# A change to a kernel

A Trainium2 kernel in raw Bass. Each change is traced through the code before it is run; then its result is given, and at the end why.

## The inputs

From the reference program:

~~~python
kernel_name = 'mk_adaln_attn_ffn_d1_seqx_r8_0cfcb1'
~~~

The reference program's inputs, by name, type and shape:

~~~text
x: float32 [8, 128, 128]
cond_1024: float32 [8, 128]
L0_cond_Wx: float32 [128, 128]
L0_cond_Wh: float32 [128, 128]
L0_cond_b: float32 [128]
L0_attn_latent_w: float32 [128, 36]
L0_attn_latent_b: float32 [36]
L0_attn_Wd_w: float32 [16, 128, 36]
L0_attn_Wd_b: float32 [16, 36]
L0_attn_out_w: float32 [576, 128]
L0_attn_out_b: float32 [128]
L0_cond2_conv_b: float32 [128]
L0_cond2_Wp: float32 [128, 128]
L0_cond2_bp: float32 [128]
L0_cond2_Ws: float32 [128, 64]
L0_cond2_bs: float32 [64]
L0_cond2_A_log: float32 [64]
L0_cond2_dt_log: float32 [64]
L0_cond2_Wo: float32 [64, 128]
L0_cond2_bo: float32 [128]
L0_ffn_Wqkv: float32 [6, 128, 3072]
L0_ffn_q_scale: float32 [6, 64]
L0_ffn_k_scale: float32 [6, 64]
L0_ffn_Wo: float32 [6, 1024, 128]
L0_ffn_ln_g: float32 [6, 128]
L0_ffn_ln_b: float32 [6, 128]
L0_ffn_W1: float32 [6, 128, 682]
L0_ffn_b1: float32 [6, 682]
L0_ffn_W2: float32 [6, 341, 128]
L0_ffn_b2: float32 [6, 128]
~~~

## The kernel

This version passes the check below. Parts that the changes do not touch are left out, as marked.

~~~python
from contextlib import ExitStack
import concourse.bass as bass
import numpy as np
from concourse import mybir
ALU = mybir.AluOpType
ACT = mybir.ActivationFunctionType
AX_X = mybir.AxisListType.X
F32 = mybir.dt.float32
BF16 = mybir.dt.bfloat16
F32R = mybir.dt.float32r
I32 = mybir.dt.int32
P = 128
NB = 8
T = 128
D = 128
MASKED = -1e30
AH, AL = 16, 36
ODD = 64
SN = 64
DEPTH, FH, FD, WIN = 6, 16, 64, 32
INNER = FH * FD
FI = 341
# ... lines 23 to 29 stand in the diff
TANH_N = (-2.76076847742355e-16, 2.00018790482477e-13, -8.60467152213735e-11, 5.12229709037114e-08,
          1.48572235717979e-05, 6.37261928875436e-04, 4.89352455891786e-03)
TANH_Q = (1.19825839466702e-06, 1.18534705686654e-04, 2.26843463243900e-03, 4.89352518554385e-03)
# ... lines 33 to 35 left out
REST_BANKS_H, REST_BANKS_X = (2, 3), (4, 6)
# ... lines 37 to 42 left out
def constants():
    half = np.arange(0, FD, 2, dtype=np.float32)
    inv_freq = (1.0 / 10000.0 ** (half / FD)).astype(np.float32)
    t = np.arange(T, dtype=np.float32)
    freqs = t[:, None] * inv_freq[None, :]
    base = ((half + 0.4 * FD) / (1.4 * FD)).astype(np.float32)
    power = (t - T // 2) / np.float32(WIN // 2)
# ... lines 50 to 56 stand in the diff
    window = np.where((i < j) | (i > j + WIN), MASKED, 0.0)
    shift = (j == i + 1).astype(np.float32)
    return {
# ... lines 60 to 69 left out
def heads_of(tile, n, d=FD):
    return tile.rearrange("p (h d) -> p h d", d=d)
def program(nc, A, out):
    ctx = ExitStack()
    with ctx:
        def sb(name, shape, dt=F32):
            return ctx.enter_context(nc.sbuf_tensor(name, shape, dt))
        def sem(name):
            return ctx.enter_context(nc.semaphore(name))
        bank = ctx.enter_context(nc.psum_tensor("bank", [P, 8, BANK], F32))
# ... lines 80 to 109 left out
        w1 = sb("w1", [D, 2, 2 * FI])
        b1 = sb("b1", [P, 2, 2 * FI])
# ... lines 112 to 115 left out
        qk_scale = sb("qk_scale", [P, 2, DEPTH, FD])
        rope_l = sb("rope_l", [P, DEPTH, 4, FD])
# ... lines 118 to 120 left out
        X = sb("X", [P, NB, D])
# ... lines 122 to 124 left out
        prob = sb("prob", [P, FH * T])
        probT = sb("probT", [P, FH, T])
        att = sb("att", [P, INNER])
        attT = sb("attT", [P, 8, T])
        qT = sb("qT", [P, 8, T])
# ... lines 130 to 136 stand in the diff
        x1T = sb("x1T", [D, 2, NB - 1 + T])
        gate_z = sb("gate_z", [SN, NB * T + 2])
        gate_zb = gate_z[:, 0:NB * T].rearrange("p (b t) -> p b t", t=T)
# ... lines 140 to 150 left out
        ss = sb("ss", [P, 4, 8])
        rs = sb("rs", [P, 4, 8])
        halfs = sb("halfs", [P, 8])
        eps = sb("eps", [P, 1])
        warm = sb("warm", [P, 2])
        qk = sb("qk", [P, 4, BANK])
        xm = sb("xm", [P, 2, D])
# ... lines 158 to 162 left out
        xnT = sb("xnT", [D, T])
# ... lines 164 to 171 left out
        def own(which, *shape):
            size, at = int(np.prod(shape)), own_at[which]
# ... lines 174 to 215 left out
        ring = nc.dram_tensor('diag_ring', (RING, P, 2, NB, D), F32, kind='Internal').ap()
# ... lines 217 to 223 left out
        pool_up = sem("pool_up")
# ... lines 225 to 290 left out
        warm_ready = sem("warm_ready")
        xs_ready = sem("xs_ready")
        xT_ready = sem("xT_ready")
        xsT_ready = sem("xsT_ready")
        qkv_ready = sem("qkv_ready")
        sq_ready = sem("sq_ready")
# ... lines 297 to 318 stand in the diff
        sh_ready = sem("sh_ready")
        st_link = sem("st_link")
        var_ready = sem("var_ready")
# ... lines 322 to 324 left out
        xnT_copied = sem("xnT_copied")
        hg_ready = sem("hg_ready")
# ... lines 327 to 333 left out
        x_ready = sem("x_ready")
# ... lines 335 to 348 left out
        def value(eng, x):
            return x if isinstance(x, int) else eng.snap(x)
        def place(eng, unit):
            return value(eng, unit % NB), value(eng, unit // NB), value(eng, (unit // NB) % 2)
        def one(tile, n):
            return tile[:, n] if isinstance(n, int) else tile[:, bass.ds(n, 1)].rearrange(
                "p a n -> p (a n)")
# ... lines 356 to 360 left out
        def _(sp):
# ... lines 362 to 371 left out
            for n, name in enumerate(("L0_ffn_q_scale", "L0_ffn_k_scale")):
                sp.dma_start(qk_scale[:, n].rearrange("p l d -> p (l d)"),
                             over_rows(A[name].rearrange("l d -> (l d)"), DEPTH * FD)).then_inc(in_const, 16)
# ... lines 375 to 410 left out
            def send_diagonals_x(step, slot):
                for d in range(2):
                    src = x_part[d][:, step, :] if isinstance(step, int) else x_part[d][:, bass.ds(step, 1), :].rearrange(
                        "p a n -> p (a n)")
                    dst = bass.AP(ring.tensor, (slot * P * 2 + d) * NB * D, [[2 * NB * D + 1, P], [D, NB], [1, 1]])
# ... lines 416 to 454 left out
            for layer in range(2, DEPTH):
                sp.wait_ge(in_w, LAYER_LOADS * layer)
                sp.wait_ge(x_ready, NB * layer)
# ... lines 458 to 462 left out
        def _(pool):
# ... lines 464 to 486 left out
            pool.memset(latb[:], 0.0)
            pool.memset(kv_aug[:], 1.0).then_inc(pool_up, 1)
            pool.wait_ge(in_const, IN_CONST)
# ... lines 490 to 496 stand in the diff
            pool.memset(xsT[:], 0.0)
            pool.memset(decay[:], 1.0).then_inc(pool_up, 1)
            pool.wait_ge(pool_up, 2)
            pool.memset(decay[:, :, 0:1], 0.0)
            for layer in range(DEPTH):
                for n in range(2):
                    pool.tensor_tensor(rope_l[:, layer, 2 * n:2 * n + 2, :], rope[:, 2 * n:2 * n + 2, :],
                                       qk_scale[:, n, layer, :].unsqueeze(1).to_broadcast([P, 2, FD]), ALU.mult)
            pool.wait_ge(cond_ready, 1)
            for k in range(NB):
                pool.tensor_scalar(conv_w[:, k, :], wp[:], condT[:, k:k + 1], None, ALU.mult)
            def triangle(n, src, half, done):
                rows = slice(4 * half, 4 * half + 4)
                pool.tensor_tensor(tri[n][:, rows, :], upto[:].unsqueeze(1).to_broadcast([P, 4, D]),
                                   src[:, rows].unsqueeze(2).to_broadcast([P, 4, D]), ALU.mult).then_inc(done, 1)
            def place_sums_x(half, count):
# ... lines 513 to 515 left out
                pool.tensor_tensor(adds[1][:, rows, :, 1], src,
                                   offset[:, 0:1].unsqueeze(2).to_broadcast([P, 4, D]), ALU.add)
                pool.tensor_scalar(adds[1][:, rows, 0:D - 1, 2], src[:, :, 0:D - 1], -1.0, OFFSET, ALU.mult, ALU.add).then_inc(
                    sum_placed[1], 1)
            def diagonal(n, d, half, values, done):
                rows = slice(4 * half, 4 * half + 4)
                pool.tensor_tensor(diag[n][:, d, rows, :], eye[:].unsqueeze(1).to_broadcast([P, 4, D]),
                                   values.unsqueeze(2).to_broadcast([P, 4, D]), ALU.mult).then_inc(done, 1)
            def minus_h(count):
                pool.wait_ge(guess_placed, count)
                pool.tensor_tensor(adds[0][:, 0:4, 0:D - 1, 2], adds[0][:, 0:4, 0:D - 1, 1],
                                   signs[:, 1:2].unsqueeze(2).to_broadcast([P, 4, D - 1]), ALU.mult).then_inc(minus_placed[0], 1)
# ... lines 528 to 530 left out
            pool.tensor_scalar(minus_eye, eye[:], -1.0, None, ALU.mult).then_inc(rnn_const, 1)
# ... lines 532 to 538 left out
            with pool.Fori(0, T) as t:
                this, two = value(pool, t + 1), value(pool, 2 * t)
# ... lines 541 to 560 left out
            pool.tensor_tensor(x_tok[:], x_tok[:], outb[:].unsqueeze(1).to_broadcast([P, NB, D]),
                               ALU.add).then_inc(pool_up, 1)
            def keep(i, par, new, mid, old, ahead):
                if mid:
                    pool.wait_ge(a_x1, value(pool, i))
                    pool.tensor_copy(one(X1, value(pool, i - 1)), x1s[:, 1 - par, :]).then_inc(a_kept, 1)
            slots(pool, NB, 3, keep)
            def slot(i, par, new, score, mid, old, ahead):
                def link(ins, semaphore, count):
# ... lines 570 to 589 stand in the diff
                def norm():
                    half = place(pool, i - 2)[2]
                    pool.wait_ge(var_ready, i - 1)
                    link(pool.tensor_tensor(rstd[:, 0:1], mv[:, 1:2], eps[:], ALU.add), ln_link, i - 1)
# ... lines 594 to 603 stand in the diff
        @block.scalar
        def _(act):
            act.wait_ge(xT_pe, 2)
            act.copy(xT[:, 0:T, 4:8].rearrange("c t b -> c b t"), heads_of(bank[:, 1, :], 4, T)).then_inc(xT_sb, 1)
            act.wait_ge(bp_pe, 1)
            act.activation(bpc[:], bank[:, 3, 0:1], ACT.Identity, bias=bp[:], scale=1.0).then_inc(bpc_ready, 1)
            def lower_h():
                for n in range(4, 8):
                    ins = act.activation(diag[0][:, 1, n, :], eye[:], ACT.Copy, scale=part[:, 1, n:n + 1])
                ins.then_inc(diag_lower_h[1], 1)
            def triangle_mid():
                for n in (2, 3):
                    ins = act.activation(tri[0][:, n, :], upto[:], ACT.Copy, scale=h_now[:, n:n + 1])
                ins.then_inc(tri_h_mid, 1)
            def take_sums_x(half, count):
                sums_ = bank[:, SUM_BANKS_X[half], :]
                act.wait_ge(sum_ready[1], count)
                act.activation(guess_x[:, 4 * half:4 * half + 4, 1:], sums_.rearrange("p (n k) -> p n k", k=D),
                               ACT.Identity, bias=offset[:, 1:2], scale=1.0).then_inc(guessed, 1)
                act.activation(bank[:, REST_BANKS_X[half], :], sums_, ACT.Identity, bias=offset[:, 0:1],
                               scale=-1.0).then_inc(less_guess, 1)
            def place_guess_h(half, count):
                act.wait_ge(sum_ready[0], count)
                act.activation(adds[0][:, 4 * half:4 * half + 4, :, 1], bank[:, half, :].rearrange("p (n k) -> p n k", k=D),
                               ACT.Identity, bias=offset[:, 0:1], scale=1.0).then_inc(guess_placed, 1)
            def less_guess_of_h():
                act.activation(bank[:, REST_BANKS_H[1], :], bank[:, 1, :], ACT.Identity, bias=offset[:, 1:2],
                               scale=-1.0).then_inc(less_guess_h, 1)
            def place_minus_h():
                act.activation(adds[0][:, 4:8, 0:D - 1, 2],
                               bank[:, 1, :].rearrange("p (n k) -> p n k", k=D)[:, :, 0:D - 1], ACT.Identity,
                               bias=offset[:, 1:2], scale=-1.0).then_inc(minus_placed[1], 1)
# ... lines 636 to 654 left out
            with act.Fori(0, T) as t:
                this, two = value(act, t + 1), value(act, 2 * t)
# ... lines 657 to 675 left out
            def latent(i, par, new, mid, old, ahead):
                i = value(act, i)
                four = value(act, 4 * i)
                two = value(act, 2 * i)
                def exp(n, sub):
                    act.wait_ge(a_sub, sub)
                    act.activation(prob[:, 1024 * n:1024 * n + 1024], prob[:, 1024 * n:1024 * n + 1024], ACT.Exp,
                                   scale=float(D // AH) ** -0.5).then_inc(a_exp, 1)
                def probs(c):
                    act.wait_ge(a_pT, four + (c - 3))
                    act.copy(probT[:, 4 * c:4 * c + 4, :], heads_of(bank[:, 4 + c % 2, :], 4, T)).then_inc(a_pTe, 1)
                if new:
                    act.wait_ge(a_kv, i + 1)
                    act.activation(kvT[:, par, :], bank[0:ODD + AL, 7, 0:T], ACT.Identity, bias=latb[:],
                                   scale=1.0).then_inc(a_kvT, 1)
                if mid:
                    exp(1, two)
                if new:
                    act.wait_ge(a_kn, i + 1)
                    act.copy(kv_aug[:, par, 0:AL], bank[:, 7, T:T + AL]).then_inc(a_kna, 1)
# ... lines 696 to 698 left out
                if old:
                    act.wait_ge(a_x1T, i - 1)
                    act.copy(x1T[:, par, NB - 1:], bank[:, 1, 0:T]).then_inc(a_x1Te, 1)
# ... lines 702 to 706 left out
                if old:
# ... lines 708 to 711 left out
                    act.activation(one(gate_c, b), bank[SN:2 * SN, 0, 0:T], ACT.Tanh, bias=bpc[SN:2 * SN, :],
                                   scale=1.0).then_inc(g_pre, 1)
                if mid:
                    act.wait_ge(a_zT, two - 1)
                    act.copy(attT[:, 0:3, :], heads_of(bank[:, 4, 0:3 * T], 3, T)).then_inc(a_zTe, 1)
                    act.wait_ge(a_zT, two)
                    act.copy(attT[:, 3, :], bank[:, 5, 0:T])
                    act.copy(attT[0:64, 4, :], bank[0:64, 5, T:2 * T]).then_inc(a_zTe, 1)
# ... lines 720 to 725 left out
            act.activation(gate_e[:], gate_e[:], ACT.Exp, scale=-1.0).then_inc(g_a, 1)
            act.wait_ge(g_a, 2)
            act.activation(gate_e[:], gate_e[:], ACT.Ln, bias=1.0).then_inc(g_a, 1)
            def bring(unit, par):
                act.wait_ge(x_ready, unit + 1)
                act.copy(xs[:, par, :], one(X, place(act, unit)[0])).then_inc(xs_ready, 1)
            def shifted(unit, par):
                act.wait_ge(xT_ready, unit + 1)
                act.copy(xsT[0:64, par, :], bank[0:64, 4, 0:T])
                act.copy(xsT[64:128, par, 1:T], bank[64:128, 4, 0:T - 1]).then_inc(xsT_ready, 1)
            def slot(i, par, new, score, mid, old, ahead):
                i = value(act, i)
                four = value(act, 4 * i)
                two = value(act, 2 * i)
                def square(c):
                    act.wait_ge(qkv_ready, value(act, 6 * i) + (c + 1))
                    if c >= 2 or score:
                        act.wait_ge(ss_ready, four + (c - 1))
                    act.activation(sq[:, c % 2, :], bank[:, c % 2, :], ACT.Square).then_inc(sq_ready, 1)
# ... lines 745 to 769 stand in the diff
                    layer = place(act, i - 3)[1]
# ... lines 771 to 815 stand in the diff
            act.wait_ge(warm_ready, 1)
            slots(act, UNITS, 4, slot)
        @block.vector
        def _(dve):
# ... lines 820 to 822 left out
            dve.tensor_copy(xT[:, 0:T, 0:4].rearrange("c t b -> c b t"), heads_of(bank[:, 0, :], 4, T)).then_inc(xT_sb, 1)
# ... lines 824 to 833 left out
            for link in (2, 3):
                dve.memset(fix_keep[:, :, :, link:10:3], 1.0)
# ... lines 836 to 848 left out
            def open_step(this):
                dve.wait_ge(h_made, this)
                dve.tensor_copy(h_now[:], h_own).then_inc(h_static, 1)
                dve.tensor_tensor(tri[0][:, 0:2, :], upto[:].unsqueeze(1).to_broadcast([P, 2, D]),
                                  h_own[:, 0:2].unsqueeze(2).to_broadcast([P, 2, D]), ALU.mult).then_inc(tri_h_first, 1)
                n_u = upper(part[:, 0, :], h_own)
                after(n_u)
                dve.tensor_tensor(part[:, 1, :], h_own, part[:, 0, :], ALU.subtract).then_inc(split_h, 1)
            def difference_h(half, count):
                sums_ = bank[:, half, :].rearrange("p (n k) -> p n k", k=D)
                dst = bank[:, REST_BANKS_H[half], :].rearrange("p (n k) -> p n k", k=D)
# ... lines 860 to 862 left out
                dve.scalar_tensor_tensor(out=dst[:, :, 1:], in0=sums_[:, :, 0:D - 1], scalar=-OFFSET, in1=placed[:, :, 1:],
                                         op0=ALU.add, op1=ALU.subtract).then_inc(diff_ready, 1)
# ... lines 865 to 872 left out
            def tanh():
# ... lines 874 to 898 left out
                num, den = f_guess[:, :, 1, 3], f_guess[:, :, 2, 3]
# ... lines 900 to 952 left out
            with dve.Fori(0, T // UNROLL) as turn:
                count[0] = 0
                dve.sem_clear(rnn_op)
                for u in range(UNROLL):
                    t = UNROLL * turn + u
                    this, two = value(dve, t + 1), value(dve, 2 * t)
# ... lines 959 to 978 left out
            def maxima(n, ready, done_max, done_sub, count):
                scores = bank[:, 2:4, :].rearrange("p a (h t) -> p (a h) t", t=T)
                dve.wait_ge(ready, count + 1)
                dve.tensor_reduce(mx[:, n, :], scores, AX_X, ALU.max).then_inc(done_max, 1)
                dve.wait_ge(done_max, count + 1)
                dve.tensor_tensor(prob[:, 1024 * n:1024 * n + 1024].rearrange("p (h t) -> p h t", t=T), scores,
                                  mx[:, n, :].unsqueeze(2).to_broadcast([P, 8, T]), ALU.subtract).then_inc(done_sub, 1)
            def latent(i, par, new, mid, old, ahead):
                i = value(dve, i)
                if new:
                    for c in (0, 1):
                        dve.wait_ge(a_q, 2 * i + (c + 1))
                        dve.tensor_tensor(qT[0:ODD + AL, 4 * c:4 * c + 4, :], heads_of(bank[0:ODD + AL, c, :], 4, T),
                                          wdb[:, 4 * c:4 * c + 4].unsqueeze(2).to_broadcast([ODD + AL, 4, T]),
                                          ALU.add).then_inc(a_qT, 1)
                    maxima(0, a_s, a_mx, a_sub, 2 * i)
                if mid:
                    for c in (0, 1):
                        y = bank[:, 6 + c, 0:8 * (AL + 1)].rearrange("p (h d) -> p h d", d=AL + 1)
                        rd = rden[:, 8 * c:8 * c + 8]
                        dve.wait_ge(a_pv, 2 * i + (c - 1))
                        dve.reciprocal(rd, y[:, :, AL]).then_inc(a_rd, 1)
                        dve.wait_ge(a_rd, 2 * i + (c - 1))
                        dve.tensor_tensor(att[:, 8 * c * AL:8 * (c + 1) * AL].rearrange("p (h d) -> p h d", d=AL),
                                          y[:, :, 0:AL], rd.unsqueeze(2).to_broadcast([P, 8, AL]),
                                          ALU.mult).then_inc(a_norm, 1)
                if new:
                    maxima(1, a_s, a_mx, a_sub, 2 * i + 1)
                if mid:
# ... lines 1008 to 1011 left out
                    dve.tensor_tensor(x1s[:, 1 - par, :], bank[:, 6, 0:D], one(x_tok, j), ALU.add).then_inc(a_x1, 1)
            dve.wait_ge(in_att, IN_ATT)
            dve.wait_ge(pool_up, 3)
            slots(dve, NB, 3, latent)
            last = [0]
            def link(ins):
                last[0] += 1
                ins.then_inc(g_v, 1)
                dve.wait_ge(g_v, last[0])
            dve.wait_ge(g_a, 1)
            link(dve.tensor_scalar(gate_z[:], gate_z[:], 0.0, None, ALU.max))
            dve.wait_ge(g_a, 3)
            link(dve.tensor_tensor(gate_z[:], gate_z[:], gate_e[:], ALU.add))
            rate, dt = gate_z[:, NB * T:NB * T + 1], gate_z[:, NB * T + 1:NB * T + 2]
            link(dve.tensor_scalar(small[:, 0:1], rate, dt, None, ALU.mult))
            link(dve.tensor_scalar(small[:, 1:2], small[:, 0:1], -1.0, 1.0, ALU.mult, ALU.add))
            dve.tensor_scalar(decay[:], decay[:], small[:, 1:2], None, ALU.mult)
            flat_u = gate_u[:].rearrange("p b t -> p (b t)")
            link(dve.scalar_tensor_tensor(out=gate_e[:, 0:NB * T], in0=gate_z[:, 0:NB * T], scalar=dt, in1=flat_u,
                                          op0=ALU.mult, op1=ALU.mult))
            link(dve.tensor_tensor_scan(flat_u, decay[:].rearrange("p b t -> p (b t)"), gate_e[:, 0:NB * T], 0.0,
                                        ALU.mult, ALU.add))
            link(dve.tensor_tensor(gate_c[:], gate_c[:], gate_u[:], ALU.mult))
            dve.tensor_copy(small[:, 2:3], small[:, 1:2]).then_inc(g_y, 1)
            for c in (0, 1):
                dve.wait_ge(g_out, c + 1)
                dve.tensor_tensor(X[:, 4 * c:4 * c + 4, :], heads_of(bank[:, c, :], 4, D),
                                  bo2[:].unsqueeze(1).to_broadcast([P, 4, D]), ALU.add).then_inc(x_ready, NB // 2)
            def slot(i, par, new, score, mid, old, ahead):
                i = value(dve, i)
# ... lines 1042 to 1100 stand in the diff
                    both = value(dve, i - 1)
# ... lines 1102 to 1111 stand in the diff
                    dve.tensor_scalar(xn[:, 64:128], bank[:, 6, 0:64], mv[:, 0:1], rstd[:, 1:2], ALU.subtract,
                                      ALU.mult).then_inc(xn_ready, 1)
            slots(dve, UNITS, 4, slot)
            dve.wait_ge(a_kept, NB)
            dve.wait_ge(x_ready, NB + UNITS)
            dve.tensor_tensor(o_fin[:], X[:], X1[:], ALU.add).then_inc(fin_ready, 1)
        @block.tensor
        def _(pe):
# ... lines 1120 to 1127 left out
            def times(dst, n, w, d, a, b):
                return pe.matmul(dst, w_part[:, n, w], diag[n][:, d, a:b, :].rearrange("p n k -> p (n k)"),
# ... lines 1130 to 1142 left out
            def rests_x(half, count, landed):
                a, b = 4 * half, 4 * half + 4
                at = bank[:, REST_BANKS_X[half], :]
# ... lines 1146 to 1167 left out
            with pe.Fori(0, T) as t:
                this, two = value(pe, t + 1), value(pe, 2 * t)
# ... lines 1170 to 1198 left out
            def transposed(dst, src, cols, n, done):
                for m in range(n):
                    ins = pe.transpose(dst[:, m * T:(m + 1) * T], src[:, cols + m * P:cols + (m + 1) * P], eye[:])
                ins.then_inc(done, 1)
            def prob_block(h):
                return 1024 * (h // 8) + 512 * (h % 2) + P * (h % 8 // 2)
            def probs_transposed(c, done):
                for m in range(4):
                    at = prob_block(4 * c + m)
                    ins = pe.transpose(bank[:, 4 + c % 2, m * T:(m + 1) * T], prob[:, at:at + P], eye[:])
                ins.then_inc(done, 1)
# ... lines 1210 to 1212 left out
            def scores(n, q, k, width, done):
# ... lines 1214 to 1219 left out
            def latent(i, par, new, mid, old, ahead):
                later = not isinstance(i, int) or i >= 3
                i = value(pe, i)
                four = value(pe, 4 * i)
                two = value(pe, 2 * i)
                def probs(c):
                    pe.wait_ge(a_exp, two + (c // 2 - 1))
                    if c >= 2:
                        pe.wait_ge(a_pTe, four + (c - 5))
                    elif old:
                        pe.wait_ge(a_zTe, two + (c - 3))
                    probs_transposed(c, a_pT)
                def all_scores(n):
                    if n == 1 or mid:
                        pe.wait_ge(a_sub, two + n)
                    mask(0)
                    pe.wait_ge(a_qT, two + (n + 1))
                    scores(n, qT, lambda rows, m: kvT[rows, par, :], AL, a_s)
# ... lines 1238 to 1288 left out
                if mid:
                    pe.wait_ge(a_norm, two)
                    transposed(bank[:, 4, :], att, 0, 3, a_zT)
                    pe.transpose(bank[:, 5, 0:T], att[:, 384:512], eye[:])
                    pe.transpose(bank[0:64, 5, T:2 * T], att[:, 512:576], eye[:]).then_inc(a_zT, 1)
                if mid:
                    pe.wait_ge(a_zTe, two)
# ... lines 1296 to 1301 left out
            pe.wait_ge(pool_up, 3)
# ... lines 1303 to 1315 left out
            def turn(unit, par):
                pe.wait_ge(xs_ready, unit + 1)
                pe.transpose(bank[:, 4, 0:T], xs[:, par, :], eye[:]).then_inc(xT_ready, 1)
            def slot(i, par, new, score, mid, old, ahead):
                first = isinstance(i, int) and i <= 3
                i = value(pe, i)
                four = value(pe, 4 * i)
                two = value(pe, 2 * i)
                if new:
                    _, layer, half = place(pe, i)
                    pe.wait_ge(in_w, LAYER_LOADS * layer + LAYER_LOADS)
                    w = one(qkv_w, half)
                    pe.wait_ge(xsT_ready, i + 1)
                def project(c):
                    at = (0, INNER, BANK, INNER + BANK, 2 * INNER, 2 * INNER + BANK)[c]
                    if c >= 2:
                        pe.wait_ge(rot_ready, four + (c - 1))
                    elif score:
                        pe.wait_ge(v_ready, two + (c - 1))
                    pe.matmul(bank[:, c % 2, :], xsT[:, par, :], w[:, at:at + BANK], start=True,
# ... lines 1336 to 1396 stand in the diff
                        ins = pe.matmul(bank[:, 6, 0:D], attT[:, m, :], wo_j[:, :, m, :].rearrange("p a n -> p (a n)"),
                                        start=(m == 0), stop=(m == 7))
                    ins.then_inc(o_ready, 1)
# ... lines 1400 to 1411 left out
                if old:
                    half_k = place(pe, i - 3)[2]
                    w1_k, w2_k = one(w1, half_k), w2[:, bass.ds(half_k, 1)]
# ... lines 1415 to 1473 stand in the diff
_INS = ["x", "cond_1024", "L0_cond_Wx", "L0_cond_Wh", "L0_cond_b", "L0_attn_latent_w", "L0_attn_latent_b",
        "L0_attn_Wd_w", "L0_attn_Wd_b", "L0_attn_out_w", "L0_attn_out_b", "L0_cond2_conv_b", "L0_cond2_Wp",
        "L0_cond2_bp", "L0_cond2_Ws", "L0_cond2_bs", "L0_cond2_A_log", "L0_cond2_dt_log", "L0_cond2_Wo",
# ... lines 1477 to 1492 left out
~~~

## The check

Each version is built for the chip and then run in the instruction-level simulator with its race detector on. The run must end, and the outputs must be finite and agree with the reference within bounds. A version can fail by a data race, a semaphore race, a deadlock, NaN or inf, wrong values, a read of memory that it has not written, or a refusal by the build. The simulator fills memory that was never written with NaN and refuses most reads of bytes that still belong to an earlier tile.

## Change 1, to the kernel above

~~~diff
--- before.py
+++ after.py
@@ -23,7 +23,7 @@
 FI_CUTS = [(0, 128), (128, 256), (256, FI)]
 HALF = FD // 2
 UNITS = DEPTH * NB
-PV_CUTS = [(0, 6), (6, 11), (11, 16)]
+SCORE_SCALE = 8.0
 BANK = 512
 TANH_CLAMP = 7.99881172180175781
 SMALL_SQ = float(np.float32(0.0004) * np.float32(0.0004))
@@ -50,7 +50,7 @@
     scale = (base[None, :] ** power[:, None]).astype(np.float32)
     cos, sin = np.cos(freqs), np.sin(freqs)
     rot = [np.concatenate(a, 1) for a in (
-        (cos * scale, cos * scale), (sin * scale, -sin * scale),
+        (SCORE_SCALE * cos * scale, SCORE_SCALE * cos * scale), (SCORE_SCALE * sin * scale, -SCORE_SCALE * sin * scale),
         (cos / scale, cos / scale), (sin / scale, -sin / scale))]
     i, j = np.arange(T)[:, None], np.arange(T)[None, :]
     causal = np.where(i >= j, 0.0, MASKED)
@@ -130,7 +130,9 @@
         kT = sb("kT", [P, 8, T])
         mx = sb("mx", [P, 2, 8])
         rden = sb("rden", [P, FH])
-        v_aug = sb("v_aug", [P, 2, FH, FD + 1])
+        less_mx = sb("less_mx", [P, 2, 8])
+        den = sb("den", [P, 2, 8])
+        v_tok = sb("v_tok", [P, 2, FH, FD])
         kvT = sb("kvT", [ODD + AL, 2, T])
         kv_aug = sb("kv_aug", [P, 2, AL + 1])
         x1s = sb("x1s", [P, 2, D])
@@ -297,22 +299,24 @@
         rot_ready = sem("rot_ready")
         ss_ready = sem("ss_ready")
         rot_sum = sem("rot_sum")
+        rs_ready = sem("rs_ready")
         ln_link = sem("ln_link")
         qk_ready = sem("qk_ready")
         v_ready = sem("v_ready")
-        qkT_ready = sem("qkT_ready")
-        qkT_copied = sem("qkT_copied")
+        qkT_ready = [sem("qT_ready"), sem("kT_ready")]
+        qkT_copied = [sem("qT_copied"), sem("kT_copied")]
         s_ready = sem("s_ready")
         s_max = sem("s_max")
+        s_less = sem("s_less")
         s_sub = sem("s_sub")
-        s_exp = sem("s_exp")
-        pT_ready = sem("pT_ready")
-        pT_copied = sem("pT_copied")
-        pv_ready = sem("pv_ready")
-        pv_den = sem("pv_den")
-        att_ready = sem("att_ready")
-        attT_ready = sem("attT_ready")
-        attT_copied = sem("attT_copied")
+        s_exp = [sem("s_exp%d" % n) for n in range(2)]
+        s_den = sem("s_den")
+        s_rden = [sem("s_rden%d" % n) for n in range(2)]
+        p_ready = sem("p_ready")
+        pT_ready = [sem("pT_ready%d" % n) for n in range(2)]
+        pT_copied = [sem("pT_copied%d" % n) for n in range(2)]
+        attT_ready = [sem("attT_ready%d" % n) for n in range(2)]
+        attT_copied = [sem("attT_copied%d" % n) for n in range(2)]
         o_ready = sem("o_ready")
         xm_ready = sem("xm_ready")
         xmb_ready = sem("xmb_ready")
@@ -490,7 +494,6 @@
             pool.tensor_copy(masks[:], masks32[:])
             pool.wait_ge(in_x, 64)
             pool.tensor_copy(eye16[:], eye[:])
-            pool.memset(v_aug[:], 1.0)
             pool.memset(halfs[:], -0.5)
             pool.memset(eps[:], 1e-5)
             pool.memset(x1T[:], 0.0)
@@ -570,20 +573,20 @@
                     ins.then_inc(semaphore, 1)
                     pool.wait_ge(semaphore, count)
                 i = value(pool, i)
-                def chunk(c):
+                def rotated(c):
                     pool.wait_ge(rot_ready, four + (c + 1))
                     if score:
-                        pool.wait_ge(qkT_ready, four + (c - 3))
+                        pool.wait_ge(qkT_ready[c % 2], value(pool, 2 * i + (c // 2 - 1)))
                     o, c_, s_ = (r.rearrange("p (h s d) -> p h s d", s=2, d=HALF)
                                  for r in (qk[:, c, :], rot_c[:, c % 2, :], rot_s[:, c % 2, :]))
                     pool.tensor_tensor(o, c_, s_[:, :, ::-1, :], ALU.add).then_inc(rot_sum, 1)
-                    heads_summed = value(pool, four + (c + 1))
-                    pool.wait_ge(pool_up, 1)
-                    pool.wait_ge(ss_ready, heads_summed)
-                    link(pool.tensor_scalar(rs[:, c, :], ss[:, c, :], 1e-24, None, ALU.max),
-                         rot_sum, twelve + (3 * c + 2))
+                def unit_length(c):
+                    pool.wait_ge(ss_ready, four + (c + 1))
+                    eight = value(pool, 8 * i)
+                    link(pool.tensor_scalar(rs[:, c, :], ss[:, c, :], 1e-24, None, ALU.max), rs_ready, eight + (2 * c + 1))
                     link(pool.tensor_tensor(rs[:, c, :], rs[:, c, :], halfs[:, 0:8], ALU.pow),
-                         rot_sum, twelve + (3 * c + 3))
+                         rs_ready, eight + (2 * c + 2))
+                    pool.wait_ge(rot_sum, four + (c + 1))
                     pool.tensor_tensor(heads_of(qk[:, c, :], 8), heads_of(qk[:, c, :], 8),
                                        rs[:, c, :].unsqueeze(2).to_broadcast([P, 8, FD]),
                                        ALU.mult).then_inc(qk_ready, 1)
@@ -594,10 +597,10 @@
                     pool.tensor_tensor(rstd[:, 1:2], rstd[:, 0:1], halfs[:, 0:1], ALU.pow).then_inc(rstd_ready, 1)
                     pool.tensor_tensor(xmb[:, par, :], xm[:, par, :], one(b2, half), ALU.add).then_inc(xmb_ready, 1)
                 if new:
-                    twelve = value(pool, 12 * i)
                     four = value(pool, 4 * i)
                     for c in range(4):
-                        chunk(c)
+                        rotated(c)
+                        unit_length(c)
                 if mid:
                     norm()
             slots(pool, UNITS, 4, slot)
@@ -745,25 +748,38 @@
                 def values(c):
                     act.wait_ge(qkv_ready, value(act, 6 * i) + (c + 5))
                     if mid:
-                        act.wait_ge(pv_ready, 3 * i - 3)
-                    act.copy(v_aug[:, par, 8 * c:8 * c + 8, 0:FD], heads_of(bank[:, c, :], 8)).then_inc(v_ready, 1)
-                def exp(n, sub):
-                    act.wait_ge(s_sub, sub)
-                    act.activation(prob[:, 1024 * n:1024 * n + 1024], prob[:, 1024 * n:1024 * n + 1024], ACT.Exp,
-                                   scale=8.0).then_inc(s_exp, 1)
+                        act.wait_ge(attT_ready[c], i - 1)
+                    act.copy(v_tok[:, par, 8 * c:8 * c + 8, :], heads_of(bank[:, c, :], 8)).then_inc(v_ready, 1)
                 def probs(c):
-                    act.wait_ge(pT_ready, four + (c - 7))
-                    act.copy(probT[:, 4 * c:4 * c + 4, :], heads_of(bank[:, 4 + c % 2, :], 4, T)).then_inc(pT_copied, 1)
+                    act.wait_ge(pT_ready[c % 2], two + (c // 2 - 3))
+                    act.copy(probT[:, 4 * c:4 * c + 4, :], heads_of(bank[:, 4 + c % 2, :], 4, T)).then_inc(
+                        pT_copied[c % 2], 1)
                 def turned(c):
-                    act.wait_ge(qkT_ready, four + (c - 3))
+                    act.wait_ge(qkT_ready[c % 2], two + (c // 2 - 1))
                     dst = (qT, kT)[c % 2]
                     h = 4 * (c // 2)
-                    act.copy(dst[:, h:h + 4, :], heads_of(bank[:, 4 + c % 2, :], 4, T)).then_inc(qkT_copied, 1)
+                    act.copy(dst[:, h:h + 4, :], heads_of(bank[:, 4 + c % 2, :], 4, T)).then_inc(qkT_copied[c % 2], 1)
+                def exp_of_rows():
+                    act.wait_ge(s_sub, i)
+                    act.activation(prob[:, 0:1024], prob[:, 0:1024], ACT.Exp).then_inc(s_exp[0], 1)
+                def exp_of_heads():
+                    act.wait_ge(s_less, i)
+                    for h in range(8):
+                        at = (h % 4) * T
+                        ins = act.activation(prob[:, 1024 + h * T:1024 + (h + 1) * T], bank[:, 2 + h // 4, at:at + T],
+                                             ACT.Exp, bias=less_mx[:, 1, h:h + 1], scale=1.0,
+                                             accum_out=den[:, 1, h:h + 1])
+                    ins.then_inc(s_exp[1], 1)
+                def attended(c):
+                    act.wait_ge(attT_ready[c], i - 1)
+                    act.copy(attT[:, 4 * c:4 * c + 4, :], heads_of(bank[:, 4 + c, :], 4, T)).then_inc(attT_copied[c], 1)
                 if new:
                     square(0)
                 if score:
+                    turned(1)
                     turned(0)
-                    turned(1)
+                if ahead:
+                    bring(i + 1, 1 - par)
                 if new:
                     square(1)
                 if old:
@@ -771,45 +787,44 @@
                     act.wait_ge(xnT_ready, i - 2)
                     act.activation(xnT[:], bank[:, 6, 0:T], ACT.Identity, scale=ln_g[:, bass.ds(layer, 1)],
                                    bias=ln_b[:, bass.ds(layer, 1)]).then_inc(xnT_copied, 1)
+                act.wait_ge(warm_ready, two + 1)
+                act.activation(warm[:, 1:2], warm[:, 0:1], ACT.Gelu).then_inc(warm_ready, 1)
                 if mid:
                     probs(0)
                     probs(1)
-                    exp(1, two - 2)
-                if score:
-                    turned(2)
-                    turned(3)
                 if new:
                     square(2)
-                if mid:
-                    probs(2)
-                    probs(3)
-                if score:
-                    exp(0, two - 1)
-                if new:
-                    square(3)
-                act.wait_ge(warm_ready, two + 1)
-                act.activation(warm[:, 1:2], warm[:, 0:1], ACT.Gelu).then_inc(warm_ready, 1)
-                if new:
-                    values(0)
                 if old:
                     act.wait_ge(gate_ready, i - 2)
                     act.activation(gate_g[:], gate_in[:], ACT.Gelu).then_inc(gelu_ready, 1)
+                if score:
+                    turned(3)
+                    turned(2)
+                act.wait_ge(warm_ready, two + 2)
+                act.activation(warm[:, 1:2], warm[:, 0:1], ACT.Exp).then_inc(warm_ready, 1)
+                if mid:
+                    probs(3)
+                if new:
+                    square(3)
+                if mid:
+                    probs(2)
+                if score:
+                    exp_of_rows()
+                if mid:
+                    attended(1)
+                    attended(0)
+                if new:
+                    values(0)
                 if ahead:
-                    bring(i + 1, 1 - par)
-                if mid:
-                    for c in (0, 1):
-                        act.wait_ge(attT_ready, two + (c - 3))
-                        act.copy(attT[:, 4 * c:4 * c + 4, :], heads_of(bank[:, 4 + c, :], 4, T)).then_inc(attT_copied, 1)
+                    shifted(i + 1, 1 - par)
                 if old:
                     act.wait_ge(hgT_ready, i - 2)
                     act.copy(hgT[:, 0:2, :], heads_of(bank[:, 7, 0:2 * T], 2, T))
                     act.copy(hgT[0:FI - 256, 2, :], bank[0:FI - 256, 7, 2 * T:3 * T]).then_inc(hgT_copied, 1)
-                if ahead:
-                    shifted(i + 1, 1 - par)
+                if score:
+                    exp_of_heads()
                 if new:
                     values(1)
-                act.wait_ge(warm_ready, two + 2)
-                act.activation(warm[:, 1:2], warm[:, 0:1], ACT.Exp).then_inc(warm_ready, 1)
             bring(0, 0)
             shifted(0, 0)
             act.copy(warm[:], eye[:, 0:2]).then_inc(warm_ready, 1)
@@ -1042,59 +1057,80 @@
                 four = value(dve, 4 * i)
                 if new:
                     layer = place(dve, i)[1]
-                    twelve = value(dve, 12 * i)
                 def rotate(c):
                     head = heads_of(bank[:, c % 2, :], 8)
                     dve.wait_ge(sq_ready, four + (c + 1))
                     if c >= 2 or score:
-                        dve.wait_ge(rot_sum, twelve + (3 * c - 5))
+                        dve.wait_ge(rot_sum, four + (c - 1))
                     for n, dst in ((0, rot_c), (1, rot_s)):
                         table = rope_l[:, bass.ds(layer, 1), 2 * (c % 2) + n, :]
                         ins = dve.tensor_tensor(heads_of(dst[:, c % 2, :], 8), head, table.to_broadcast([P, 8, FD]),
                                                 ALU.mult)
                     ins.then_inc(rot_ready, 1)
                     dve.tensor_reduce(ss[:, c, :], heads_of(sq[:, c % 2, :], 8), AX_X, ALU.add).then_inc(ss_ready, 1)
-                def normalise(c):
-                    a, b = PV_CUTS[c]
-                    o = bank[:, 6 + c % 2, 0:(b - a) * (FD + 1)].rearrange("p (h d) -> p h d", d=FD + 1)
-                    rd = rden[:, a:b]
-                    three = 3 * i + (c - 5)
-                    dve.wait_ge(pv_ready, three)
-                    dve.reciprocal(rd, o[:, :, FD]).then_inc(pv_den, 1)
-                    dve.wait_ge(pv_den, three)
-                    dve.tensor_tensor(heads_of(att[:, a * FD:b * FD], b - a), o[:, :, 0:FD],
-                                      rd.unsqueeze(2).to_broadcast([P, b - a, FD]), ALU.mult).then_inc(att_ready, 1)
-                if mid:
-                    maxima(1, s_ready, s_max, s_sub, 2 * i - 3)
+                scores = bank[:, 2:4, :].rearrange("p a (h t) -> p (a h) t", t=T)
+                def rows_of(n):
+                    return prob[:, 1024 * n:1024 * n + 1024].rearrange("p (h t) -> p h t", t=T)
+                def maximum(n, done):
+                    dve.wait_ge(s_ready, two + (n - 1))
+                    dve.tensor_reduce(less_mx[:, n, :], scores, AX_X, ALU.max, negate=True).then_inc(done, 1)
+                def subtract():
+                    dve.wait_ge(s_max, i)
+                    dve.tensor_tensor(rows_of(0), scores, less_mx[:, 0, :].unsqueeze(2).to_broadcast([P, 8, T]),
+                                      ALU.add).then_inc(s_sub, 1)
+                def denominators():
+                    dve.wait_ge(s_exp[0], i)
+                    dve.tensor_reduce(den[:, 0, :], rows_of(0), AX_X, ALU.add).then_inc(s_den, 1)
+                def reciprocals(n):
+                    if n == 0:
+                        dve.wait_ge(s_den, i)
+                    else:
+                        dve.wait_ge(s_exp[1], i)
+                    dve.reciprocal(rden[:, 8 * n:8 * n + 8], den[:, n, :]).then_inc(s_rden[n], 1)
+                def normalise(n):
+                    dve.wait_ge(s_rden[n], i)
+                    dve.tensor_tensor(rows_of(n), rows_of(n),
+                                      rden[:, 8 * n:8 * n + 8].unsqueeze(2).to_broadcast([P, 8, T]),
+                                      ALU.mult).then_inc(p_ready, 1)
+                two = value(dve, 2 * i)
+                if old:
+                    batch_k, _, half_k = place(dve, i - 3)
+                    bias = one(b1, half_k)
+                if mid:
+                    mine = xm[:, par, :]
                 if new:
                     rotate(0)
                     rotate(1)
-                if score:
-                    maxima(0, s_ready, s_max, s_sub, 2 * i - 2)
-                if new:
-                    rotate(2)
-                if mid:
-                    normalise(0)
-                    normalise(1)
-                    normalise(2)
-                if new:
-                    rotate(3)
-                if old:
-                    batch_k, _, half_k = place(dve, i - 3)
-                    bias = one(b1, half_k)
+                if old:
                     count = value(dve, 2 * i - 5)
                     dve.wait_ge(hg_ready, count)
                     dve.tensor_tensor(gate_in[:], bank[:, 7, 0:FI], bias[:, FI:2 * FI], ALU.add).then_inc(gate_ready, 1)
+                if score:
+                    maximum(0, s_max)
+                    subtract()
+                if old:
                     dve.wait_ge(hg_ready, count + 1)
                     dve.tensor_tensor(bank[:, 6, 0:FI], bank[:, 6, 0:FI], bias[:, 0:FI], ALU.add).then_inc(val_ready, 1)
+                if new:
+                    rotate(2)
+                if score:
+                    maximum(1, s_less)
                 if old:
                     dve.wait_ge(val_ready, i - 2)
                     dve.wait_ge(gelu_ready, i - 2)
                     dve.tensor_tensor(hg[:], bank[:, 6, 0:FI], gate_g[:], ALU.mult).then_inc(mul_ready, 1)
-                if mid:
-                    mine = xm[:, par, :]
+                if score:
+                    denominators()
+                if new:
+                    rotate(3)
+                if score:
+                    reciprocals(0)
+                if mid:
                     dve.wait_ge(o_ready, i - 1)
                     dve.tensor_tensor(mine, bank[:, 6, 0:D], one(X, place(dve, i - 2)[0]), ALU.add).then_inc(xm_ready, 1)
+                if score:
+                    normalise(0)
+                if mid:
                     dve.wait_ge(sh_ready, i - 1)
                     dve.bn_stats(stats[:, 0, :], mine[:, 0:64])
                     dve.bn_stats(stats[:, 1, :], bank[:, 6, 0:64]).then_inc(st_link, 1)
@@ -1102,10 +1138,14 @@
                     dve.wait_ge(ones_ready, 1)
                     dve.wait_ge(st_link, both)
                     dve.bn_aggr(mv[:], stats[:].rearrange("p a n -> p (a n)")).then_inc(var_ready, 1)
+                if score:
+                    reciprocals(1)
                 if old:
                     dve.wait_ge(y_ready, i - 2)
                     dve.wait_ge(xmb_ready, i - 2)
                     dve.tensor_tensor(one(X, batch_k), bank[:, 7, 0:D], xmb[:, 1 - par, :], ALU.add).then_inc(x_ready, 1)
+                if score:
+                    normalise(1)
                 if mid:
                     dve.wait_ge(rstd_ready, i - 1)
                     dve.tensor_scalar(xn[:, 0:64], mine[:, 0:64], mv[:, 0:1], rstd[:, 1:2], ALU.subtract, ALU.mult)
@@ -1336,61 +1376,53 @@
                               stop=True).then_inc(qkv_ready, 1)
                 def probs(c):
                     if c % 2 == 0:
-                        pe.wait_ge(s_exp, two + (c // 2 - 3))
+                        pe.wait_ge(p_ready, two + (c // 2 - 3))
                     if score:
-                        pe.wait_ge(qkT_copied, four + (c - 3))
+                        pe.wait_ge(qkT_copied[c % 2], two + (c // 2 - 1))
                     elif c < 2:
-                        pe.wait_ge(attT_copied, two + (c - 5))
+                        pe.wait_ge(attT_copied[c], i - 2)
                     else:
-                        pe.wait_ge(pT_copied, four + (c - 9))
-                    probs_transposed(c, pT_ready)
+                        pe.wait_ge(pT_copied[c % 2], two - 3)
+                    probs_transposed(c, pT_ready[c % 2])
                 def turn_qk(c):
                     pe.wait_ge(qk_ready, four + (c - 3))
-                    if c < 2 and old:
-                        pe.wait_ge(attT_copied, two + (c - 5))
-                    elif c >= 2 and mid:
-                        pe.wait_ge(pT_copied, four + (c - 9))
-                    elif c >= 2 or mid:
-                        pe.wait_ge(qkT_copied, four + (c - 5))
-                    transposed(bank[:, 4 + c % 2, :], qk[:, c, :], 0, 4, qkT_ready)
+                    if c >= 2 and mid:
+                        pe.wait_ge(pT_copied[c % 2], two - 3)
+                    elif c >= 2:
+                        pe.wait_ge(qkT_copied[c % 2], two - 1)
+                    elif old:
+                        pe.wait_ge(attT_copied[c], i - 2)
+                    transposed(bank[:, 4 + c % 2, :], qk[:, c, :], 0, 4, qkT_ready[c % 2])
                 def masked(n):
-                    if n == 1 or mid:
-                        pe.wait_ge(s_sub, two + (n - 2))
+                    if n == 1:
+                        pe.wait_ge(s_sub, i)
+                    elif mid:
+                        pe.wait_ge(s_exp[1], i - 1)
                     mask(1)
                 def all_scores(n):
-                    pe.wait_ge(qkT_copied, four + (2 * n - 2))
+                    for which in range(2):
+                        pe.wait_ge(qkT_copied[which], two + (n - 1))
                     scores(n, qT, lambda rows, m: kT[rows, m, :], FD, s_ready)
                 def values(c):
-                    a, b = PV_CUTS[c]
-                    pe.wait_ge(pT_copied, four + ((b + 3) // 4 - 8))
+                    pe.wait_ge(pT_copied[1 - c], two + (c - 3))
+                    pe.wait_ge(pT_copied[c], two - 2)
+                    pe.wait_ge(v_ready, two - 2)
+                    for m in range(4):
+                        for odd in (0, 1):
+                            h = 8 * c + 2 * m + odd
+                            ins = pe.matmul(bank[64 * odd:64 * odd + 64, 4 + c, m * T:(m + 1) * T], v_tok[:, par, h, :],
+                                            probT[:, h, :], start=True, stop=True)
+                    ins.then_inc(attT_ready[c], 1)
+                def widen(c):
                     if c == 0:
-                        if old:
-                            pe.wait_ge(xnT_copied, i - 2)
-                        pe.wait_ge(v_ready, two - 2)
-                    if c == 1 and not first:
+                        pe.wait_ge(xnT_copied, i - 2)
                         pe.wait_ge(x_ready, i + 5)
-                    if c == 2:
-                        pe.wait_ge(att_ready, 3 * i - 5)
-                    for h in range(a, b):
-                        ins = pe.matmul(bank[:, 6 + c % 2, (h - a) * (FD + 1):(h - a + 1) * (FD + 1)],
-                                        probT[:, h, :], v_aug[:, par, h, :], start=True, stop=True)
-                    ins.then_inc(pv_ready, 1)
-                def widen():
-                    pe.wait_ge(xnT_copied, i - 2)
-                    for c in (0, 1):
-                        if mid:
-                            pe.wait_ge(att_ready, 3 * i + (c - 4))
-                        elif c == 0:
-                            pe.wait_ge(x_ready, i + 5)
-                        pe.matmul(bank[:, 7 - c, 0:FI], xnT[:], w1_k[:, (1 - c) * FI:(2 - c) * FI],
-                                  start=True, stop=True).then_inc(hg_ready, 1)
-                def turn_att(c):
-                    pe.wait_ge(att_ready, 3 * i - 3)
-                    pe.wait_ge(pT_copied, four + (c - 5))
-                    transposed(bank[:, 4 + c, :], att, 512 * c, 4, attT_ready)
+                    pe.matmul(bank[:, 7 - c, 0:FI], xnT[:], w1_k[:, (1 - c) * FI:(2 - c) * FI],
+                              start=True, stop=True).then_inc(hg_ready, 1)
                 def attention_out():
                     wo_j = o_w[:, bass.ds(place(pe, i - 2)[2], 1)]
-                    pe.wait_ge(attT_copied, two - 2)
+                    for c in range(2):
+                        pe.wait_ge(attT_copied[c], i - 1)
                     if old:
                         pe.wait_ge(mul_ready, i - 2)
                     for m in range(8):
@@ -1415,59 +1447,62 @@
                 if new:
                     project(0)
                 if score:
+                    turn_qk(1)
+                if new:
+                    project(1)
+                if score:
                     turn_qk(0)
-                    turn_qk(1)
-                if new:
-                    project(1)
                 if old:
                     pe.wait_ge(xn_ready, i - 2)
                     pe.transpose(bank[:, 6, 0:T], xn[:], eye[:]).then_inc(xnT_ready, 1)
                 if mid:
+                    probs(1)
                     probs(0)
-                    probs(1)
                 if score:
                     masked(0)
                     all_scores(0)
+                if old:
+                    widen(0)
+                if new:
+                    project(2)
+                if old:
+                    widen(1)
+                if score:
+                    turn_qk(3)
                     turn_qk(2)
-                    turn_qk(3)
-                if new:
-                    project(2)
+                if new:
+                    project(3)
+                if mid:
+                    probs(3)
+                if score:
+                    masked(1)
                 if mid:
                     probs(2)
-                    probs(3)
+                if score:
+                    all_scores(1)
+                if mid:
+                    values(1)
                     values(0)
-                    values(1)
-                if new:
-                    project(3)
-                if mid:
-                    values(2)
                 if new:
                     project(4)
                 if old:
-                    widen()
-                if mid:
-                    turn_att(0)
-                    turn_att(1)
-                if new:
-                    project(5)
-                if score:
-                    masked(1)
-                if old:
                     turn_hidden()
+                if ahead:
+                    if mid:
+                        pe.wait_ge(attT_copied[0], i - 1)
+                    elif score:
+                        pe.wait_ge(qkT_copied[0], two)
+                    turn(i + 1, 1 - par)
                 if mid:
                     attention_out()
-                if ahead:
-                    if score and not mid:
-                        pe.wait_ge(qkT_copied, four - 1)
-                    turn(i + 1, 1 - par)
                 if old:
                     narrow()
                 if mid:
                     pe.wait_ge(xm_ready, i - 1)
                     pe.matmul(bank[:, 6, 0:64], shift[:], xm[:, par, 64:128], start=True, stop=True).then_inc(
                         sh_ready, 1)
-                if score:
-                    all_scores(1)
+                if new:
+                    project(5)
             pe.wait_ge(x_ready, NB)
             turn(0, 0)
             slots(pe, UNITS, 4, slot)
~~~

### Trace

1. Hunks in order.
 - Constants: `PV_CUTS` goes and `SCORE_SCALE = 8.0` enters the q rotation table.
 - Buffers: `v_aug` is replaced by `less_mx`, `den`, `v_tok`.
 - Semaphores: many are split per parity or half; `p_ready`, `s_less`, `s_den`, `s_rden`, `rs_ready` are new.
 - Pool: the `v_aug` memset goes; `chunk` becomes `rotated` + `unit_length`.
 - ACT: `exp` becomes `exp_of_rows` and `exp_of_heads` (from banks 2/3, `accum_out`); `attended` is new; the order is changed.
 - DVE: probabilities are normalised in `prob`, before the transposition; the order is changed.
 - PE: values now give the transposed output in banks 4/5; order becomes probs(1), probs(0), probs(3), probs(2), and turn_qk(1), (0), (3), (2).

2. Roles per slot i: new is unit i, score is i-1, mid is i-2, old is i-3. `norm` waits `var_ready` i-1 under mid, and old waits `xn_ready` i-2, so mid starts at slot 2 and old at slot 3.

3. Scale. The factor 8 moves from `scale=8.0` to the q table, rows 0 and 1 of `rope_l`. Lengths come from `sq`, the square of the unrotated bank, so they are unaffected. The masks are 0 or -1e30, unaffected in effect by an unscaled mask. `less_mx` is the negated maximum, added by `subtract` and used as `bias` by ACT. Values agree.

4. Value layout. Head h = 8c+2m+odd lands at partitions 64·odd, bank 4+c, block m, then at `attT[:, 4c+m]`. Feature 64h+d equals 512c+128m+64·odd+d, which is that chunk and partition. The product of `v_tok` as stationary [P,64] and `probT[:, h, :]` gives [64,T]. This is right, and each output is a single start/stop matmul.

5. Pool. `rotated(c)` waits `qkT_ready[c % 2]` at 2i+c//2-1. Unit i-1 chunk c is increment 2(i-1)+c//2+1, the same number. `rs_ready` counts 8 per unit, and `eight` supplies 8i+2c+1 and +2. `halfs` is written before the `pool_up` increment that Pool waited on at 2. No gap appears here.

6. Banks 2/3. `masked(0)` waits `s_exp[1]` i-1, the last read by ACT. `masked(1)` waits `s_sub` i, the last read of half 0. `less_mx[:,1]` is rewritten after `s_ready` 2i, which follows `masked(0)` on PE, hence the earlier ACT read. `den[:,1]` is rewritten after `s_less`, which DVE posts after its previous `reciprocals(1)`. These close.

7. Banks 4/5. `turn_qk(3)` waits `pT_copied[1]` 2i-3, which is probs(1) of this slot. `probs(3)` waits `qkT_copied[1]` 2i. `values(1)` needs `pT_copied` 2i-2 on both. `turn(i + 1)` waits `attT_copied[0]` i-1; the next `turn_qk(0)` lies behind `project(0)`, which waits `xsT_ready`. No conflict found.

8. Banks 6/7. `widen(0)` waits `x_ready` i+5, which is unit i-4 finished (8+i-3). `widen(1)` follows `xnT_copied`, so ACT has read bank 6. `attention_out` waits `mul_ready`.

9. Now the changed order of the transposes. The wait in `probs` reads `if c % 2 == 0: pe.wait_ge(p_ready, two + (c // 2 - 3))`. It sat before the first of each pair while the order was 0, 1, 2, 3. The new calls are `probs(1)` then `probs(0)`, and `probs(3)` then `probs(2)`. The odd call therefore goes first with no `p_ready` wait. What it reads is `prob`, rewritten in place by `normalise(n)` on DVE. Does another wait order it?

10. Slots i ≥ 3. Before `probs(1)`, PE waits `xn_ready` i-2. DVE posts that at the end of slot i-1, after `normalise(0)` and `normalise(1)` of unit i-2. VectorE is strict FIFO, by the Trainium skill's TensorE page, so both are earlier. Ordered.

11. probs(3) in slot 2. Before it PE runs `project(2)`, waiting `rot_ready` 4·2+1 = 9. That is `rotate(0)` of DVE slot 2, behind `normalise(1)` of slot 1. Ordered there too.

12. probs(1) in slot 2, where old is false and the `xn_ready` wait is absent. DVE slot 1 runs rotate 0, rotate 1, maximum(0), subtract, rotate 2, maximum(1), denominators, rotate 3, reciprocals(0), normalise(0), reciprocals(1), normalise(1). Which PE waits up to `probs(1)` come from after normalise(0)?
 - `project(5)` of slot 1: `rot_ready` 4+4 = 8, rotate 3, before normalise(0).
 - `project(0)`: `xsT_ready` 3 (ACT shifted, slot 1) and `v_ready` 3.
 - `turn_qk(1)`: `qk_ready` 8-2 = 6, Pool chunk 1 of unit 1, which depends on rotate 1.
 - `project(1)`: `v_ready` 4, ACT `values(1)`, after `exp_of_heads` (`s_less` 1, maximum(1)) and `project(5)`.
 - `turn_qk(0)`: `qk_ready` 5.
 - `probs(1)` itself: `qkT_copied[1]` 3, ACT `turned(1)`, which follows `square(0)` with `ss_ready` 7 (rotate 2's reduce).

 The latest DVE event in all of this is rotate 3. Neither `reciprocals(0)` nor `normalise(0)` is reached.

13. Same bytes? `prob_block(4..7)` gives 512, 640, 768 and 896 or their permutation, with 128 columns each, inside `prob[:, 0:1024]`. `normalise(0)` writes exactly `rows_of(0)`, that range. So PE reads blocks of `prob` that DVE may still be multiplying by `rden`. `probs(0)` waits `p_ready` 1, but only after the transposes of `probs(1)` were issued, and the waits come too late for them. A Pool or ACT path does not help: ACT's `turned(1)` follows only the events listed, and Pool slot 1 does not wait on `p_ready`.

14. Remaining places. Tail slot 49 has old true, so `xn_ready` covers it. For cycles, DVE's `hg_ready` wait is met by `widen(0)` after `all_scores(0)`; `maximum(1)` needs project(3), `probs(3)` and `probs(2)`, all fed by rotate 0/1 and ACT turns; `project(5)` needs rotate 3, which needs square(3), placed earlier on ACT. No cycle is seen. The `accum_out` lowering is not printed; the `slots` body is also left out, and its flags are taken from the counts in step 2.

15. Weighing. The one gap is the odd-first order against the even-only `p_ready` wait, bare only in slot 2. Nothing on any printed path orders `normalise(0)` of unit 0 with the transposes of `probs(1)`. A race detector should report the unordered read of `prob` on PE against the DVE write before any output is compared. Wrong values would be the milder alternative if timing overlaps. The forecast is a data race.

Verdict before the run: it fails with a data race (chance of passing: 13 in 100).

### Result

The version failed with a data race.

~~~text
RaceCondition: Single-core race (core 0)
READ(prob) without proper synchronization with prior op WRITE(prob) which is DVE instruction #5915, but this READ is only synchronized with DVE instructions through #5912.
Prior Instruction I-2586 : DVE TensorTensor wait:S[s_rden0]>=1 out=[dt.float32@prob_set:[[2048, 128], [1, 1024]]] in=[dt.float32@prob_set:[[2048, 128], [1, 1024]], dt.float32@rden_set:[[16, 128], [1, 8], [0, 128]]] op=AluOpType.mult  update:S[p_ready]++1
Current Instruction I-4241 :  PE Matmult wait:S[kT_copied]>=3 out=[dt.float32@bank_set+2560:[[4096, 128], [1, 128]]] in=[dt.float32@eye_set:[[128, 128], [1, 128]], dt.float32@prob_set+256:[[2048, 128], [1, 128]]] start_tensor_calc=True stop_tensor_calc=True is_transpose=True tile_size=(128, 128) tile_position=(0, 0) 
~~~

## Trying a fix

Steps 9, 12 and 13 found this fault. I-4241 is the first transpose of `probs(1)` in slot 2 (`kT_copied` 3, `prob` offset 256), and DVE #5915 is `normalise(0)` posting `p_ready`. The `p_ready` wait must stand before the odd call, which now opens each pair.

~~~diff
--- before.py
+++ after.py
@@ -1376,5 +1376,5 @@
                               stop=True).then_inc(qkv_ready, 1)
                 def probs(c):
-                    if c % 2 == 0:
+                    if c % 2 == 1:
                         pe.wait_ge(p_ready, two + (c // 2 - 3))
                     if score:
~~~

`probs(1)` now waits for `p_ready` 2i-3 and `probs(3)` for 2i-2, the increments of `normalise(0)` and `normalise(1)` for unit i-2. The even calls follow in PE order. Both increments come from DVE slot i-1, which needs nothing from PE slot i, so no cycle arises. The counts do not change, because `c // 2` is equal within a pair. The remaining risk is a second fault in the left-out lines or the `accum_out` lowering. Chance of passing: 86 in 100.

The patched version passed the check.

The pass confirms the moved wait and shows no second fault in the simulator; the patched version was not run on a chip. The patch cures the fault: each pair's first call waits for the multiply that wrote its bytes, and the even call follows on PE's queue. It adds no order beyond need and gives up nothing of the change. The left-out lines and the `accum_out` lowering, named as remaining risks, brought no failure.

## Why change 1 failed

The deciding rule, from the Trainium skill's architecture overview, is that engines run in parallel and are ordered only by semaphores. Before the change the same `if c % 2 == 0:` stood on `s_exp` and was enough, because `probs(0)` was ahead of `probs(1)` on PE's queue. A chip could transpose probabilities not yet normalised.

The trace in hindsight. The forecast was right, and step 12 decided it: its list of PE's waits ends short of the multiply. Step 9 found the even-only wait behind it.

Step 13 errs in "gives 512, 640, 768 and 896 or their permutation": `prob_block` gives 256, 768, 384 and 896 for heads 4 to 7. All four blocks lie inside columns 0 to 1023, so the overlap stands.

Step 2 took the flags of the left-out `slots` body from the counts; the message's wait value fits slot 2. The failure bears on steps 9, 12, 13 and 15. The patched version's pass supports the checks of steps 6 to 8 and the cycle check of step 14 in the simulator.

To carry over. When a change reorders calls on an engine's queue, check every wait that only one of them issues: a call that relied on a neighbour's earlier wait loses it once it goes first. Test the first trips separately, where waits from later pipeline stages are still absent.
